# A change to a kernel

A Trainium2 kernel in raw Bass for eight cores. Each change is traced through the code before it is run; then its result is given, and at the end why.

## The inputs

The reference program's inputs, by name, type and shape, before any split over the cores:

~~~text
L0_attn_a_x: float32 [8, 2048, 1024]
L0_attn_a_W_in: float32 [1024, 4096]
L0_attn_a_conv_w: float32 [2048, 1, 4]
L0_attn_a_W_x: float32 [2048, 32]
L0_attn_a_W_dt: float32 [16, 2048]
L0_attn_a_b_dt: float32 [2048]
L0_attn_a_W_Bp: float32 [16, 2048]
L0_attn_a_D_param: float32 [2048]
L0_attn_a_W_out: float32 [2048, 1024]
L0_attn_b_W: float32 [2048, 1024]
L0_ffn_w_gate: int32 [3072, 1024]
L0_ffn_w_up: int32 [3072, 1024]
L0_ffn_w_down: int32 [1024, 3072]
~~~

## The kernel

This version passes the check below. Parts that the changes do not touch are left out, as marked.

~~~python
import math
import numpy as np
import ml_dtypes
import concourse.bass as bass
import concourse.mybir as mybir
from concourse.bass_utils import run_bass_kernel_spmd
F32 = mybir.dt.float32
BF16 = mybir.dt.bfloat16
I32 = mybir.dt.int32
AF = mybir.ActivationFunctionType
ALU = mybir.AluOpType
AX = mybir.AxisListType
P = 128
D = 1024
ND = 8
DI = 2048
NCI = 16
L = 2048
NT = 16
H = 3072
NH = 24
TCM = 512
NKM = L // TCM
NPAIR = NKM * 8
TCF = 512
NKF = L // TCF
EPS = 1e-5
BASE = 16512
TH_MIN = 1.0 - 2.0 * math.exp(-1e-4)
TH_MAX = 1.0 - 2.0 / math.e
def blocks(view, off, step, n, inner):
    return bass.AP(view.tensor, view.offset + off,
                   [list(view.ap[0]), [step, n], [1, inner]])
def build_nc():
    nc = bass.Bass("TRN2", target_bir_lowering=False)
    x_ext = nc.dram_tensor("x", [L, D], F32, kind="ExternalInput")
    w_in = nc.dram_tensor("w_in", [16 * P, 2048], F32, kind="ExternalInput")
    conv_wt = nc.dram_tensor("conv_wt", [P, 64], F32, kind="ExternalInput")
# ... lines 39 to 44 left out
    wgu_i = nc.dram_tensor("wgu_i", [H, 2048], I32, kind="ExternalInput")
    wd_i = nc.dram_tensor("wd_i", [H, D], I32, kind="ExternalInput")
    ident_e = nc.dram_tensor("ident", [P, P], BF16, kind="ExternalInput")
    mask_e = nc.dram_tensor("mask", [P, P], F32, kind="ExternalInput")
    out_ext = nc.dram_tensor("out", [L, D], F32, kind="ExternalOutput")
    xs1 = nc.dram_tensor("xs1", [L, D], F32)
    xs2 = nc.dram_tensor("xs2", [L, D], F32)
    xs3 = nc.dram_tensor("xs3", [L, D], F32)
    wgu_c = nc.dram_tensor("wgu_c", [H, 2048], BF16)
    wd_c = nc.dram_tensor("wd_c", [H, D], BF16)
    def sb(name, off, cols, dt, rows=P):
        return nc.alloc_sbuf_tensor_at(name, [rows, cols], dt, offset=off)
    ident = sb("ident_s", BASE, 128, BF16)
    mask = sb("mask_s", BASE + 256, 128, F32)
    convw = sb("convw", BASE + 768, 64, F32)
    dpar = sb("dpar", BASE + 1024, 16, F32)
    carry = sb("carry", BASE + 1088, 16, F32)
    eps = sb("eps", BASE + 1152, 4, F32)
# ... lines 63 to 65 left out
    bns = sb("bns", BASE + 1632, 24, F32)
    fmv = sb("fmv", BASE + 1728, 8, F32)
    fsd = sb("fsd", BASE + 1760, 8, F32)
    frstd = sb("frstd", BASE + 1792, 8, F32)
    fnmr = sb("fnmr", BASE + 1824, 8, F32)
# ... lines 71 to 79 left out
    F0 = BASE + 2560
    win = sb("win", F0, 32768, BF16)
    wout = sb("wout", F0 + 65536, 16384, BF16)
    xnt = [sb(f"xnt{i}", F0 + 98304 + i * 8192, 4096, BF16) for i in range(2)]
# ... lines 84 to 89 left out
    sz = [sb(f"sz{i}", F0 + 176192 + i * 2048, 1024, BF16) for i in range(2)]
    xnb = [sb(f"xnb{i}", F0 + 180288 + i * 2048, 1024, BF16) for i in range(2)]
    wx = sb("wx", F0 + 184384, NCI * 48, BF16)
    xp = sb("xp", F0 + 185920, 512, BF16, rows=48)
    wdb = sb("wdb", F0 + 186944, 2048, BF16, rows=48)
    xt = [sb(f"xt{i}", F0 + 191040 + i * 4096, 1024, F32) for i in range(4)]
# ... lines 96 to 123 stand in the diff
    d_mst = [S(f"d_mst{i}") for i in range(4)]
    d_wgc, d_wdc = S("d_wgc"), S("d_wdc")
    d_wgu = [S(f"d_wgu{i}") for i in range(8)]
    d_wd = [S(f"d_wd{i}") for i in range(8)]
    d_xr = [S(f"d_xr{i}") for i in range(3)]
    d_fst = [S(f"d_fst{i}") for i in range(3)]
# ... lines 130 to 133 left out
    m_tr, m_xcmm, m_cv, m_zmm = S("m_tr"), S("m_xcmm"), S("m_cv"), S("m_zmm")
    m_xp, m_db, m_wo = S("m_xp"), S("m_db"), S("m_wo")
    m_sd, m_xcev, m_u, m_sz, m_th, m_a = (S("m_sd"), S("m_xcev"), S("m_u"), S("m_sz"),
                                          S("m_th"), S("m_a"))
    m_init, m_wincast, m_mv, m_xn, m_xnt = (S("m_init"), S("m_wincast"), S("m_mv"), S("m_xn"),
                                            S("m_xnt"))
    m_xpe, m_ub, m_clip, m_scan, m_y, m_res = (S("m_xpe"), S("m_ub"), S("m_clip"), S("m_scan"),
                                               S("m_y"), S("m_res"))
    m_diag, m_g = S("m_diag"), S("m_g")
    f_mv, f_sd, f_xn, f_tr, f_xnt = S("f_mv"), S("f_sd"), S("f_xn"), S("f_tr"), S("f_xnt")
    f_umm, f_silu, f_h = S("f_umm"), S("f_silu"), S("f_h")
    f_dn, f_res = S("f_dn"), S("f_res")
    a_mv, a_sd, a_st, a_xn, a_tr, a_xnt = (S("a_mv"), S("a_sd"), S("a_st"), S("a_xn"),
                                           S("a_tr"), S("a_xnt"))
    a_kmm, a_vmm, a_kev, a_vev = S("a_kmm"), S("a_vmm"), S("a_kev"), S("a_vev")
# ... lines 149 to 160 stand in the diff
    stores = {}
    n_st = [0, 0, 0]
    for r, key in enumerate(ring):
# ... lines 164 to 166 left out
    def tile_of(f, c, tt):
        return (f * NKF + c) * 4 + tt
    def stored(f, c):
        out = {}
        for cc in range(c + 1):
            for tt in range(4):
# ... lines 173 to 180 stand in the diff
            if n >= 8:
                e.wait_ge(d_wgu[n % 8], 16 * (n // 8))
            e.dma_start(wgu[hi][:], wgu_c[hi * P:(hi + 1) * P, :]).then_inc(d_wgu[n % 8], 16)
        def load_down(f, hi):
            n = f * NH + hi
            if n >= 8:
                e.wait_ge(d_wd[n % 8], 16 * (n // 8))
            e.dma_start(wd[hi][:], wd_c[hi * P:(hi + 1) * P, :]).then_inc(d_wd[n % 8], 16)
        def load_x(f, kind, c, tt):
            r = ring_at[(f, kind, c, tt)]
# ... lines 191 to 204 stand in the diff
                load_x(f, "res", c, tt)
        def load_a(t):
            if t >= 3:
                e.wait_ge(a_xn, t - 2)
            e.dma_start(ar[t % 3][:], xs2[t * P:(t + 1) * P, :]).then_inc(d_ar[t % 3], 16)
        def load_core(q):
# ... lines 211 to 247 stand in the diff
            for tt in range(4):
                t = 4 * k + tt
                e.wait_ge(m_res, t + 1)
                e.dma_start(xs1[t * P:(t + 1) * P, :], xt[tt][:]).then_inc(d_mst[tt], 16)
# ... lines 252 to 267 stand in the diff
            load_x(0, "res", 3, tt)
        e.wait_ge(f_h, 4 * NH)
# ... lines 270 to 287 left out
        for hi in range(8):
# ... lines 289 to 292 left out
        for hi in range(8, NH):
            load_gate_up(1, hi)
        e.wait_ge(a_av, NT)
        for hi in range(NH):
# ... lines 297 to 303 left out
    def pe_program(e):
        def m_transpose(j, tt):
# ... lines 306 to 312 stand in the diff
                e.wait_ge(m_sz, 8 * (j - 1))
            for dj in range(ND):
                i = e.transpose(tb[4 + tt % 2][:, dj * P:(dj + 1) * P],
                                xnb[tt % 2][:, dj * P:(dj + 1) * P], ident[:])
            i.then_inc(m_tr, 1)
        def in_proj(k, slab, bank):
            for half in range(2):
                for dj in range(ND):
                    col = slab * 2048 + dj * 256 + half * P
# ... lines 322 to 325 left out
        def xc_pair(n):
            k, p = divmod(n, 8)
            if p == 0:
                e.wait_ge(m_xnt, 4 * k + 4)
                if k >= 2:
                    e.wait_ge(m_res, 4 * (k - 2) + 3)
            if k == 0:
                e.wait_ge(m_wincast, p + 1)
            if n >= 1:
                e.wait_ge(m_xcev, n)
            in_proj(k, p, 0).then_inc(m_xcmm, 1)
        def z_pair(n):
            k, p = divmod(n, 8)
            if k == 0:
                e.wait_ge(d_wz[p], 16)
            if n >= 1:
                e.wait_ge(m_sz, n)
            else:
                e.wait_ge(m_xnt, 8)
            in_proj(k, 8 + p, 4).then_inc(m_zmm, 1)
        def conv(n):
            k, p = divmod(n, 8)
            e.wait_ge(m_diag, n + 1)
            e.wait_ge(m_xcev, n + 1)
            if n >= 1:
                e.wait_ge(m_u, n)
            if p == 0 and k >= 2:
                e.wait_ge(m_res, 4 * (k - 2) + 4)
            for half in range(2):
                for hl in range(2):
                    for j in range(4):
                        col = ((half * 2 + hl) * 4 + j) * P
# ... lines 358 to 361 left out
        def x_proj(k):
            e.wait_ge(m_u, 8 * k + 8)
            if k == 0:
                e.wait_ge(d_wx, 16)
            else:
                e.wait_ge(m_th, 16 * k)
# ... lines 368 to 372 left out
        def dt_b(n, half):
            k, p = divmod(n, 8)
            ci = 2 * p + half
            if ci == 0:
                e.wait_ge(m_xpe, k + 1)
                if k == 0:
                    e.wait_ge(d_wdb, 32)
            if 2 * n + half:
                e.wait_ge(m_th, 2 * n + half)
                e.wait_ge(m_ub, 2 * n + half)
            e.matmul(psb[6], wdb[0:17, ci * P:(ci + 1) * P], xp[0:17, :], start=True, stop=True)
            e.matmul(psb[7], wdb[32:48, ci * P:(ci + 1) * P], xp[32:48, :],
                     start=True, stop=True).then_inc(m_db, 1)
        def out_proj(k, tt, c0, c1):
            t = 4 * k + tt
# ... lines 388 to 397 stand in the diff
                    e.wait_ge(m_res, t - 2)
            for ci in range(c0, c1):
                if tt == 0 and ci % 2 == 0:
                    e.wait_ge(m_g, 8 * k + ci // 2 + 1)
                for half in range(2):
                    i = e.matmul(psb[2 * (tt % 2) + half],
                                 yb[:, ci * TCM + tt * P:ci * TCM + (tt + 1) * P],
                                 wout[:, ci * D + half * 512:ci * D + (half + 1) * 512],
# ... lines 406 to 411 stand in the diff
            xc_pair(p)
            if p >= 1:
                conv(p - 1)
            if p == 6:
                m_transpose(1, 0)
                m_transpose(1, 1)
# ... lines 418 to 451 stand in the diff
                                    fxn[tt % 2][:, dj * P:(dj + 1) * P], ident[:])
                i.then_inc(f_tr, 1)
        def a_transpose(g):
            for t in (2 * g, 2 * g + 1):
# ... lines 456 to 458 left out
                else:
                    e.wait_ge(f_h, 4 * NH)
                for dj in range(ND):
                    i = e.transpose(tb[t % 2][:, dj * P:(dj + 1) * P],
                                    axn[t % 2][:, dj * P:(dj + 1) * P], ident[:])
                i.then_inc(a_tr, 1)
# ... lines 465 to 490 stand in the diff
                        e.wait_ge(f_res, t - 1)
                    elif c == NKF - 1:
                        e.wait_ge(f_res, tile_of(f, c, 0))
                    for hi in range(NH):
                        if tt == 0:
                            e.wait_ge(f_h, q0 + hi + 1)
                            if c == 0:
                                n = f * NH + hi
# ... lines 499 to 505 stand in the diff
                    if f == 0 and c == 3 and tt >= 1:
                        a_transpose(tt - 1)
# ... lines 508 to 539 left out
        def attention():
# ... lines 541 to 549 left out
            for it in range(NT + 2):
# ... lines 551 to 568 left out
                if 1 <= it <= NT:
                    q = it - 1
                    e.wait_ge(a_exp, q + 1)
                    for g in range((q + 8) // 8):
                        if q >= 1 and g == 0:
                            e.wait_ge(a_ptev, ptg[q - 1] + 1)
                        if g == 1:
# ... lines 576 to 582 stand in the diff
                                            probs[q % 2][:, ci * P:(ci + 1) * P], ident[:])
# ... lines 584 to 590 stand in the diff
                    if it >= 9:
                        e.wait_ge(a_ptev, ptg[it])
                    for dj in range(ND):
                        i = e.transpose(tb[7][:, dj * P:(dj + 1) * P],
                                        fxn[tt % 2][:, dj * P:(dj + 1) * P], ident[:])
                    i.then_inc(f_tr, 1)
                if it >= 2:
# ... lines 598 to 601 left out
                    for half in range(2):
                        for ci in range(q + 1):
                            i = e.matmul(psb[4 + half], probt[q % 2][:, ci * P:(ci + 1) * P],
# ... lines 605 to 621 stand in the diff
                e.wait_ge(m_cv, n - 1)
                e.wait_ge(m_diag, n)
            e.copy(blocks(xcr[n % 2][:], 4, 520, 2, TCM), ps_s[:, 0:1024]).then_inc(m_xcev, 1)
        def u_out(n):
# ... lines 626 to 631 left out
            e.activation(u[:, 2 * p * TCM:2 * (p + 1) * TCM], ps_s[:, 1024:2048], AF.Silu
                         ).then_inc(m_u, 1)
        def th_out(n, half):
# ... lines 635 to 639 left out
            e.activation(th[n % 2][:, half * TCM:(half + 1) * TCM], psb[6], AF.Tanh, scale=0.5
                         ).then_inc(m_th, 1)
        def z_out(n):
# ... lines 643 to 645 left out
            e.activation(sz[n % 2][:], ps_s[:, 2048:3072], AF.Silu).then_inc(m_sz, 1)
        def decay(n):
# ... lines 648 to 657 stand in the diff
        for p in range(8):
            xc_out(p)
# ... lines 660 to 664 left out
        for n in range(NPAIR):
            k, p = divmod(n, 8)
            if k + 1 < NKM and p >= 2:
                u_out(n + 6)
            th_out(n, 0)
# ... lines 670 to 684 stand in the diff
            e.wait_ge(a_mv, g + 1)
            e.activation(asd[:, 2 * g:2 * g + 2], blocks(amv[:], 4 * g + 1, 2, 2, 1), AF.Sqrt,
                         bias=eps[:, 0:1]).then_inc(a_sd, 1)
        def store(f, c, tt):
            r = ring_at[(f, "res", c, tt)]
            t = c * 4 + tt
            e.wait_ge(f_res, tile_of(f, c, tt) + 1)
            dst = xs2 if f == 0 else out_ext
# ... lines 693 to 708 stand in the diff
                        a_sqrt(tt)
                    store(f, c, tt)
        def attention():
            for c in range(NKF):
                if 1 <= c <= 2:
                    a_sqrt(2 * c + 3)
                for j in range(8):
# ... lines 716 to 718 left out
                    e.copy(vt[:, tt * 1024 + half * 512:tt * 1024 + (half + 1) * 512],
                           psb[2 + b % 6]).then_inc(a_vev, 1)
                    if c <= 1 and j == 1:
                        a_sqrt(2 * c + 4)
            for it in range(NT + 2):
                if it < NT:
# ... lines 725 to 729 left out
                        e.wait_ge(a_ptr, ptg[q - 1])
                    e.activation(probs[q % 2][:, 0:width], ps_s[:, sbase:sbase + width], AF.Exp,
# ... lines 732 to 738 stand in the diff
                    q = it - 1
                    e.wait_ge(d_cr[q % 9], 16 * (q // 9 + 1))
                    e.activation(cr[q % 9][:], cr[q % 9][:], AF.Identity, bias=anmr[:, q:q + 1],
                                 scale=aonepr[:, q:q + 1]).then_inc(a_xpn, 1)
                if it >= 2:
# ... lines 744 to 751 stand in the diff
    def dve_program(e):
        def mean_var(tiles, outs):
            for j in range(2):
                for half in range(2):
                    e.bn_stats(bns[:, j * 12 + half * 6:j * 12 + half * 6 + 6],
                               tiles[j][:, half * 512:(half + 1) * 512])
            e.drain()
# ... lines 759 to 774 stand in the diff
            if n >= 2:
                e.wait_ge(m_tr, n - 1)
            e.tensor_scalar(xnb[tt % 2][:], xt[tt][:], frstd[:, tt:tt + 1], fnmr[:, tt:tt + 1],
                            op0=ALU.mult, op1=ALU.add).then_inc(m_xn, 1)
        def m_evac(j, tt):
            e.wait_ge(m_tr, 4 * j + tt + 1)
            e.tensor_copy(blocks(xnt[j % 2][:], tt * P, TCM, ND, P), tb[4 + tt % 2]
                          ).then_inc(m_xnt, 1)
        def w_cast(g):
            e.wait_ge(d_win[g % 4], 16 * (g // 4 + 1))
            e.tensor_copy(win[:, g * 2048:(g + 1) * 2048], win_stage[g % 4][:]
                          ).then_inc(m_wincast, 1)
        def xp_out(k):
            e.wait_ge(m_xp, k + 1)
            e.tensor_copy(xp[0:16, :], psb[6][0:16, :])
            e.tensor_copy(xp[32:48, :], psb[6][32:48, :]).then_inc(m_xpe, 1)
        def ub_out(n, half):
# ... lines 792 to 794 left out
            if half == 0:
                e.wait_ge(m_u, n + 1)
                if n >= 2:
                    e.wait_ge(m_g, n - 1)
            e.tensor_mul(ub[n % 2][:, half * TCM:(half + 1) * TCM],
                         u[:, ci * TCM:(ci + 1) * TCM], psb[7]).then_inc(m_ub, 1)
        def clip(n):
            e.wait_ge(m_th, 2 * n + 2)
            e.tensor_scalar(th[n % 2][:], th[n % 2][:], TH_MIN, TH_MAX, op0=ALU.max, op1=ALU.min
                            ).then_inc(m_clip, 1)
        def scan(n):
# ... lines 806 to 809 left out
            e.drain()
# ... lines 811 to 816 left out
            e.drain()
# ... lines 818 to 824 left out
        def m_residual(k, tt):
            t = 4 * k + tt
            e.wait_ge(d_x[tt], 16 * X_RES[k])
            e.wait_ge(m_wo, t + 1)
            for half in range(2):
# ... lines 830 to 835 stand in the diff
                e.wait_ge(d_xr[r % 3], 16 * (r // 3 + 1))
            mean_var([xr[r % 3] for r in rs],
                     [fmv[:, 2 * tt:2 * tt + 2] for tt in (2 * gi, 2 * gi + 1)]).then_inc(f_mv, 1)
        def inv_sd(mv, sdt, rs, nm, c0, n):
            e.reciprocal(rs[:, c0:c0 + n], sdt[:, c0:c0 + n])
            e.drain()
# ... lines 842 to 853 stand in the diff
                e.tensor_scalar(fxn[j][:], xr[r % 3][:], frstd[:, tt:tt + 1], fnmr[:, tt:tt + 1],
                                op0=ALU.mult, op1=ALU.add).then_inc(f_xn, 1)
# ... lines 856 to 862 stand in the diff
            ts = (2 * g, 2 * g + 1)
            for t in ts:
                e.wait_ge(d_ar[t % 3], 16 * (t // 3 + 1))
            mean_var([ar[t % 3] for t in ts], [amv[:, 2 * t:2 * t + 2] for t in ts]
                     ).then_inc(a_mv, 1)
        def a_norm(g):
            e.wait_ge(a_sd, g + 1)
            inv_sd(amv, asd, arstd, anmr, 2 * g, 2)
            e.tensor_scalar_add(aonepr[:, 2 * g:2 * g + 2], arstd[:, 2 * g:2 * g + 2], 1.0)
            e.drain()
            for t in (2 * g, 2 * g + 1):
# ... lines 874 to 880 stand in the diff
            for t in (2 * g, 2 * g + 1):
                e.wait_ge(a_tr, t + 1)
                if t == 0:
                    e.wait_ge(f_umm, 4 * NH)
                e.tensor_copy(blocks(axnt[:], t * P, 2048, ND, P), tb[t % 2]).then_inc(a_xnt, 1)
# ... lines 886 to 896 left out
        def ffn(f):
            for c in range(NKF):
                q0 = (f * NKF + c) * NH
# ... lines 900 to 912 stand in the diff
                            f_norm(f, c + 1, hi // 8)
                        if hi in (8, 16):
# ... lines 915 to 937 left out
        def attention():
# ... lines 939 to 956 left out
            for it in range(NT + 2):
                if it < NT:
                    q = it
                    width = (q + 1) * P
# ... lines 961 to 966 stand in the diff
                    e.reduce_max(nmax[:, q:q + 1], ps_s[:, sbase:sbase + width], axis=AX.X,
                                 negate=True).then_inc(a_nmax, 1)
                if 1 <= it <= NT:
                    q = it - 1
                    for g in range((q + 8) // 8):
# ... lines 972 to 975 left out
                        e.tensor_copy(probt[q % 2][:, g * 1024:g * 1024 + cnt * P],
                                      tb[6 + g][:, 0:cnt * P]).then_inc(a_ptev, 1)
                    e.reciprocal(recip[:, q:q + 1], rsum[:, q:q + 1])
                if it >= 2:
# ... lines 980 to 982 left out
                    e.drain()
# ... lines 984 to 988 left out
                if it == 5:
                    for tt in (0, 2):
                        e.drain()
# ... lines 992 to 1018 stand in the diff
                e.tensor_copy(dst, blocks(convw[:], 0, 4, NCI, 4))
                e.drain()
# ... lines 1021 to 1042 stand in the diff
        w_cast(7)
        m_evac(1, 0)
        m_norm(1, 2)
        m_evac(1, 1)
        m_norm(1, 3)
        m_evac(1, 2)
        m_evac(1, 3)
        xp_out(0)
        for k in range(NKM):
            for p in range(8):
                n = 8 * k + p
# ... lines 1054 to 1083 stand in the diff
    def pool_program(e):
        def keep(n):
            p = n % 8
            e.wait_ge(m_xcev, n + 1)
# ... lines 1088 to 1090 left out
        def taps(n):
# ... lines 1092 to 1099 left out
            e.tensor_mul(blocks(diag[n % 2][:], 0, P, 16, P), one, each).then_inc(m_diag, 1)
        def gated(n):
# ... lines 1102 to 1110 left out
            e.tensor_mul(yb[:, 2 * p * TCM:2 * (p + 1) * TCM], th[n % 2][:], sz[n % 2][:]
                         ).then_inc(m_g, 1)
# ... lines 1113 to 1119 stand in the diff
            taps(p)
            if p in (3, 5):
# ... lines 1122 to 1124 left out
        for g in range(4):
            e.dma_start(wout[:, g * 4096:(g + 1) * 4096], w_out[:, g * 4096:(g + 1) * 4096]
                        ).then_inc(d_wout, 16)
        for n in range(NPAIR):
            if n + 7 < NPAIR - 8:
# ... lines 1130 to 1140 stand in the diff
            for dj in range(ND):
                e.dma_start(wt[halfw][:, dj * 1024:(dj + 1) * 1024],
                            wt_at[dj * P:(dj + 1) * P, halfw * 1024:(halfw + 1) * 1024]
# ... lines 1144 to 1153 left out
def kernel(L0_attn_a_x, L0_attn_a_W_in, L0_attn_a_conv_w, L0_attn_a_W_x,
# ... lines 1155 to 1163 left out
    conv_wt = np.ascontiguousarray(
# ... lines 1165 to 1180 left out
    wgu_i = np.ascontiguousarray(np.concatenate(
        [np.asarray(w, np.int32).reshape(NH, P, ND, P).transpose(0, 3, 2, 1).reshape(NH, P, 1024)
         for w in (L0_ffn_w_gate, L0_ffn_w_up)], axis=2).reshape(H, 2048))
    wd_i = np.ascontiguousarray(np.asarray(L0_ffn_w_down, np.int32).T)
    ident = np.eye(P).astype(ml_dtypes.bfloat16)
    mask = np.where(np.tril(np.ones((P, P), bool)), 0.0,
# ... lines 1187 to 1199 left out
~~~

## The check

Each version is built for the chip and then run in the instruction-level simulator with its race detector on. The run must end, and the outputs must be finite and agree with the reference within bounds. A version can fail by a data race, a semaphore race, a deadlock, NaN or inf, wrong values, a read of memory that it has not written, or a refusal by the build. The simulator fills memory that was never written with NaN and refuses most reads of bytes that still belong to an earlier tile. The race detector takes semaphore waits and drains, with what follows from them, as order. Queue order serves between TensorE's matmuls and transposes, except in the row-tile case below; on another engine it does not order a compute instruction's write after an earlier compute instruction's read, whatever the distance. It also counts as data races, when nothing orders them, two engines on one PSUM bank and 32-partition quadrant, reads included; two matmuls from different row tiles of one tiling mode into one bank and quadrant; and two Pool instructions in which different Q7 cores both read or both write the same 16 partitions, the cores being counted from each operand's start partition. A wait on an engine's compute instruction covers its earlier compute instructions. Most reads of SBUF or PSUM bytes last written under another tensor's name are refused, padding included.

## Change 1, to the kernel above

~~~diff
--- before.py
+++ after.py
@@ -96,28 +96,31 @@
     win_stage = [sb(f"win_stage{i}", F0 + o, 2048, F32)
                  for i, o in enumerate((131072, 139264, 147456, 155648))]
     wgu = [sb(f"wgu{i}", F0 + i * 4096, 2048, BF16) for i in range(NH)]
-    wd = [sb(f"wd{i}", F0 + 98304 + i * 2048, 1024, BF16) for i in range(NH)]
-    hsb = sb("hsb", F0 + 147456, 12288, BF16)
-    fxnt = [sb(f"fxnt{i}", F0 + 172032 + i * 8192, 4096, BF16) for i in range(2)]
-    fxn = [sb(f"fxn{i}", F0 + 188416 + i * 2048, 1024, BF16) for i in range(2)]
-    gs = [sb(f"gs{i}", F0 + 192512 + i * 2048, 512, F32) for i in range(2)]
-    xr = [sb(f"xr{i}", F0 + 196608 + i * 4096, 1024, F32) for i in range(3)]
+    fxnt = xnt
+    wd = [sb(f"wd{i}", F0 + 114688 + i * 2048, 1024, BF16) for i in range(NH)]
+    hsb = [sb(f"hsb{i}", F0 + (163840 if i < 8 else 168000) + i * 1024, 512, BF16)
+           for i in range(NH)]
+    gs = [sb(f"gs{i}", F0 + 172032 + i * 2048, 512, F32) for i in range(2)]
+    fxn = [sb(f"fxn{i}", F0 + 192576 + i * 2048, 1024, BF16) for i in range(2)]
+    xr = [sb(f"xr{i}", F0 + 196672 + i * 4096, 1024, F32) for i in range(3)]
     wt = [sb(f"wt{i}", F0 + i * 16384, 8192, BF16) for i in range(2)]
     axnt = sb("axnt", F0 + 32768, 16384, BF16)
     kt = sb("kt", F0 + 65536, 16384, BF16)
-    vt = sb("vt", F0 + 98304, 16384, BF16)
-    probs = [sb(f"probs{i}", F0 + 131072 + i * 4096, 2048, BF16) for i in range(2)]
-    probt = [sb(f"probt{i}", F0 + 139264 + i * 4096, 2048, BF16) for i in range(2)]
-    ar = [sb("ar0", F0 + 180224, 1024, F32), sb("ar1", F0 + 184320, 1024, F32),
-          sb("ar2", F0 + 192512, 1024, F32)]
-    axn = [sb(f"axn{i}", F0 + 188416 + i * 2048, 1024, BF16) for i in range(2)]
-    cr = [sb(f"cr{i}", F0 + 147456 + i * 4096, 1024, F32) for i in range(6)] + ar
+    vt = sb("vt", F0 + 114688, 16384, BF16)
+    probs = [sb(f"probs{i}", F0 + 147456 + i * 4096, 2048, BF16) for i in range(2)]
+    probt = [sb(f"probt{i}", F0 + 155648 + i * 4096, 2048, BF16) for i in range(2)]
+    ar = [sb("ar0", F0 + 106496, 1024, F32), sb("ar1", F0 + 110592, 1024, F32),
+          sb("ar2", F0 + 172032, 1024, F32)]
+    axn = [sb(f"axn{i}", F0 + 192576 + i * 2048, 1024, BF16) for i in range(2)]
+    cr = [sb(f"cr{i}", F0 + o, 1024, F32)
+          for i, o in enumerate((163840, 167936, 176192, 180288, 184384, 188480))] + ar
     ps_s = nc.alloc_psum_tensor("ps_s", [P, 4096], F32)
     psb = [ps_s[:, i * 512:(i + 1) * 512] for i in range(8)]
     tb = [psb[i].bitcast(BF16) for i in range(8)]
     def S(name):
         return nc.alloc_semaphore(name)
-    d_const, d_wx, d_wdb, d_wout = S("d_const"), S("d_wx"), S("d_wdb"), S("d_wout")
+    d_const, d_mask, d_wx, d_wdb, d_wout = (S("d_const"), S("d_mask"), S("d_wx"), S("d_wdb"),
+                                           S("d_wout"))
     d_win = [S(f"d_win{i}") for i in range(4)]
     d_wz = [S(f"d_wz{i}") for i in range(8)]
     d_x = [S(f"d_x{i}") for i in range(4)]
@@ -149,12 +152,15 @@
     a_sc, a_nmax, a_exp, a_xpn = S("a_sc"), S("a_nmax"), S("a_exp"), S("a_xpn")
     a_ptr, a_ptev, a_av, a_x3 = S("a_ptr"), S("a_ptev"), S("a_av"), S("a_x3")
     ptg = [sum((q + 8) // 8 for q in range(qi)) for qi in range(NT + 1)]
+    def normed_in(f, c):
+        return c in ((2, 3), (1, 2, 3))[f]
+    LN2 = 8
+    def ln_of(f, c, tt):
+        return (LN2 + c * 4 if f else (c - 2) * 4) + tt
     ring = []
     for f in range(2):
-        if f == 0:
-            ring += [(f, "ln", 0, tt) for tt in range(4)]
         for c in range(NKF):
-            if c + 1 < NKF:
+            if normed_in(f, c + 1):
                 ring += [(f, "ln", c + 1, tt) for tt in range(4)]
             ring += [(f, "res", c, tt) for tt in range(4)]
     ring_at = {key: r for r, key in enumerate(ring)}
@@ -173,8 +179,8 @@
                 r = ring_at[(f, "res", cc, tt)]
                 out[r % 3] = stores[(f, "res", cc, tt)]
         return sorted(out.items())
-    X_LN = (1, 2, 3, 5)
-    X_RES = (4, 6, 7, 8)
+    X_LN = (1, 2, 3, 5, 7, 9)
+    X_RES = (4, 6, 8, 10)
     def sp_program(e):
         def load_gate_up(f, hi):
             n = f * NH + hi
@@ -191,14 +197,14 @@
             if r >= 3:
                 pf, pkind, pc, ptt = ring[r - 3]
                 if pkind == "ln":
-                    e.wait_ge(f_xn, tile_of(pf, pc, ptt) + 1)
+                    e.wait_ge(f_xn, ln_of(pf, pc, ptt) + 1)
                 else:
                     e.wait_ge(d_fst[r % 3], 16 * stores[ring[r - 3]])
             t = c * 4 + tt
             src = xs1 if f == 0 else xs3
             e.dma_start(xr[r % 3][:], src[t * P:(t + 1) * P, :]).then_inc(d_xr[r % 3], 16)
         def load_chunk(f, c):
-            if c + 1 < NKF:
+            if normed_in(f, c + 1):
                 for tt in range(4):
                     load_x(f, "ln", c + 1, tt)
             for tt in range(4):
@@ -211,37 +217,35 @@
             if q >= 9:
                 e.wait_ge(d_ast[q % 9], 16 * (q // 9))
             if q in (9, 10, 11, 12):
-                e.wait_ge(f_xn, 16 + q - 9 + 1)
+                e.wait_ge(f_xn, LN2 + q - 9 + 1)
             e.dma_start(cr[q % 9][:], xs2[q * P:(q + 1) * P, :]).then_inc(d_cr[q % 9], 16)
-        e.dma_start(ident[:], ident_e[:]).then_inc(d_const, 16)
-        e.dma_start(convw[:], conv_wt[:]).then_inc(d_const, 16)
+        for tt in range(2, 4):
+            e.dma_start(xt[tt][:], x_ext[tt * P:(tt + 1) * P, :]).then_inc(d_x[tt], 16)
         e.dma_start(dpar[:], d_par[:]).then_inc(d_const, 16)
-        e.dma_start(mask[:], mask_e[:]).then_inc(d_const, 16)
         for g in range(8):
             if g >= 4:
                 e.wait_ge(m_wincast, g - 3)
             e.dma_start(win_stage[g % 4][:], w_in[g * P:(g + 1) * P, :]).then_inc(d_win[g % 4], 16)
+        e.dma_start(mask[:], mask_e[:]).then_inc(d_mask, 16)
         for k in range(NKM):
-            if k + 2 < NKM:
-                for tt in range(4):
-                    if k == 0:
-                        e.wait_ge(m_xn, 4 + tt + 1)
-                    else:
-                        e.wait_ge(d_mst[tt], 16 * k)
-                    t = 4 * (k + 2) + tt
-                    e.dma_start(xt[tt][:], x_ext[t * P:(t + 1) * P, :]).then_inc(d_x[tt], 16)
             for tt in range(4):
-                if k + 2 < NKM:
-                    e.wait_ge(m_xn, 4 * (k + 2) + tt + 1)
+                if k == 0:
+                    e.wait_ge(m_xn, 4 + tt + 1)
                 else:
                     e.wait_ge(d_mst[tt], 16 * k)
+                t = 4 * ((k + 2) % 4) + tt
+                src = x_ext if k < 2 else xs1
+                e.dma_start(xt[tt][:], src[t * P:(t + 1) * P, :]).then_inc(d_x[tt], 16)
+            for tt in range(4):
+                e.wait_ge(m_xn, 4 * (k + 2) + tt + 1)
                 t = 4 * k + tt
                 e.dma_start(xt[tt][:], x_ext[t * P:(t + 1) * P, :]).then_inc(d_x[tt], 16)
-            if k == NKM - 1:
+            if k == 2:
                 e.wait_ge(m_xcmm, NPAIR)
                 e.wait_ge(d_wgc, 16 * NH)
                 for hi in range(8):
                     load_gate_up(0, hi)
+            elif k == 3:
                 e.wait_ge(m_zmm, NPAIR)
                 for hi in range(8, 16):
                     load_gate_up(0, hi)
@@ -252,16 +256,13 @@
         e.wait_ge(m_wo, NT)
         e.wait_ge(m_res, NT)
         e.wait_ge(m_g, NPAIR)
-        for tt in range(4):
-            e.wait_ge(d_mst[tt], 16 * NKM)
-        for tt in range(3):
-            load_x(0, "ln", 0, tt)
         for hi in range(16, NH):
             load_gate_up(0, hi)
-        load_x(0, "ln", 0, 3)
         e.wait_ge(d_wdc, 16 * NH)
         for hi in range(NH):
             load_down(0, hi)
+        for tt in range(4):
+            e.wait_ge(d_mst[tt], 16 * NKM)
         for c in range(NKF - 1):
             load_chunk(0, c)
         for tt in range(3):
@@ -306,7 +307,7 @@
             n = 4 * j + tt
             e.wait_ge(m_xn, n + 1)
             if n == 0:
-                e.wait_ge(d_const, 16 * 4)
+                e.wait_ge(d_const, 16 * 3)
             if n >= 2:
                 e.wait_ge(m_xnt, n - 1)
             if j >= 2:
@@ -388,10 +389,12 @@
             if c0 == 0:
                 if t == 0:
                     e.wait_ge(d_wout, 16 * 4)
-                if tt == 0:
-                    e.wait_ge(m_xcev, min(8 * k + 16, NPAIR))
+                if tt < 2 and k == NKM - 1:
+                    e.wait_ge(f_h, 7 + tt)
+                elif tt == 0:
+                    e.wait_ge(m_xcev, 8 * k + 16)
                 elif tt == 1:
-                    e.wait_ge(m_u, min(8 * k + 16, NPAIR))
+                    e.wait_ge(m_u, 8 * k + 16)
                 if tt >= 2:
                     e.wait_ge(m_res, t - 1)
                 elif t >= 4:
@@ -406,6 +409,27 @@
                                  start=(ci == 0), stop=(ci == NCI - 1))
             if c1 == NCI:
                 i.then_inc(m_wo, 1)
+        def gate_up(f, c, hi):
+            q = (f * NKF + c) * NH + hi
+            if c == 0:
+                n = f * NH + hi
+                e.wait_ge(d_wgu[n % 8], 16 * (n // 8 + 1))
+            if f == 0 and c == 0:
+                if hi == 0:
+                    e.wait_ge(m_xnt, 20)
+                if hi in (0, 1):
+                    e.wait_ge(m_res, 11 + hi)
+                elif hi in (8, 9):
+                    e.wait_ge(m_res, 15 + hi - 8)
+            if q >= 2:
+                e.wait_ge(f_h, q - 1)
+            for gu in range(2):
+                for dj in range(ND):
+                    col = gu * 1024 + dj * P
+                    i = e.matmul(psb[2 * (hi % 2) + gu], wgu[hi][:, col:col + P],
+                                 fxnt[c % 2][:, dj * 512:(dj + 1) * 512],
+                                 start=(dj == 0), stop=(dj == ND - 1))
+            i.then_inc(f_umm, 1)
         for tt in range(4):
             m_transpose(0, tt)
         for p in range(8):
@@ -418,34 +442,39 @@
         m_transpose(1, 2)
         m_transpose(1, 3)
         conv(7)
+        z_pair(0)
         x_proj(0)
         for k in range(NKM):
             for p in range(8):
                 n = 8 * k + p
                 dt_b(n, 0)
-                z_pair(n)
+                if n == 0:
+                    xc_pair(8)
+                else:
+                    z_pair(n)
                 dt_b(n, 1)
                 if k + 1 < NKM:
-                    xc_pair(n + 8)
+                    if n:
+                        xc_pair(n + 8)
                     if p >= 1:
                         conv(n + 7)
+                else:
+                    gate_up(0, 0, p)
             if k + 1 < NKM:
                 conv(8 * k + 15)
-            if k + 2 < NKM:
-                m_transpose(k + 2, 0)
-                m_transpose(k + 2, 1)
+            m_transpose(k + 2, 0)
+            m_transpose(k + 2, 1)
             out_proj(k, 0, 0, 14)
             if k + 1 < NKM:
                 x_proj(k + 1)
-            if k + 2 < NKM:
-                m_transpose(k + 2, 2)
-                m_transpose(k + 2, 3)
+            m_transpose(k + 2, 2)
+            m_transpose(k + 2, 3)
             out_proj(k, 0, 14, NCI)
             for tt in range(1, 4):
                 out_proj(k, tt, 0, NCI)
         def f_transpose(f, c, gi):
             for tt in (2 * gi, 2 * gi + 1):
-                n = tile_of(f, c, tt)
+                n = ln_of(f, c, tt)
                 e.wait_ge(f_xn, n + 1)
                 for dj in range(ND):
                     i = e.transpose(tb[4 + tt][:, dj * P:(dj + 1) * P],
@@ -465,26 +494,22 @@
         def ffn(f):
             for c in range(NKF):
                 q0 = (f * NKF + c) * NH
-                e.wait_ge(f_xnt, tile_of(f, c, 3) + 1)
-                for hi in range(NH):
-                    if c == 0:
-                        n = f * NH + hi
-                        e.wait_ge(d_wgu[n % 8], 16 * (n // 8 + 1))
-                    if q0 + hi >= 2:
-                        e.wait_ge(f_h, q0 + hi - 1)
-                    for gu in range(2):
-                        for dj in range(ND):
-                            col = gu * 1024 + dj * P
-                            i = e.matmul(psb[2 * (hi % 2) + gu], wgu[hi][:, col:col + P],
-                                         fxnt[c % 2][:, dj * 512:(dj + 1) * 512],
-                                         start=(dj == 0), stop=(dj == ND - 1))
-                    i.then_inc(f_umm, 1)
-                    if c + 1 < NKF and hi in (7, 15):
+                if normed_in(f, c) or f == 1:
+                    e.wait_ge(f_xnt, ln_of(f, c, 3) + 1)
+                else:
+                    e.wait_ge(m_xnt, 20 + 4 * c)
+                for hi in range(8 if f == 0 and c == 0 else 0, NH):
+                    gate_up(f, c, hi)
+                    if normed_in(f, c + 1) and hi in (7, 15):
                         if hi == 7 and tile_of(f, c, 0):
                             e.wait_ge(f_res, tile_of(f, c, 0))
                         f_transpose(f, c + 1, hi // 8)
-                if c + 1 < NKF:
-                    e.wait_ge(f_xnt, tile_of(f, c + 1, 3) + 1)
+                if normed_in(f, c + 1):
+                    e.wait_ge(f_xnt, ln_of(f, c + 1, 3) + 1)
+                elif f == 0 and c == 0:
+                    e.wait_ge(m_xnt, 24)
+                    e.wait_ge(m_th, 2 * NPAIR)
+                    e.wait_ge(m_ub, 2 * NPAIR)
                 for tt in range(4):
                     t = tile_of(f, c, tt)
                     if tt >= 2:
@@ -499,7 +524,7 @@
                                 e.wait_ge(d_wd[n % 8], 16 * (n // 8 + 1))
                         for half in range(2):
                             i = e.matmul(psb[4 + 2 * (tt % 2) + half],
-                                         hsb[:, hi * 512 + tt * P:hi * 512 + (tt + 1) * P],
+                                         hsb[hi][:, tt * P:(tt + 1) * P],
                                          wd[hi][:, half * 512:(half + 1) * 512],
                                          start=(hi == 0), stop=(hi == NH - 1))
                     i.then_inc(f_dn, 1)
@@ -576,7 +601,7 @@
                             if q >= 9:
                                 e.wait_ge(a_ptev, ptg[q])
                             if q <= 10:
-                                e.wait_ge(f_xnt, 16 + min(q - 6, 4) if q < 10 else 20)
+                                e.wait_ge(f_xnt, LN2 + min(q - 6, 4))
                         last = min(q + 1, g * 8 + 8)
                         for ci in range(g * 8, last):
                             i = e.transpose(tb[6 + g][:, (ci - g * 8) * P:(ci - g * 8 + 1) * P],
@@ -584,7 +609,7 @@
                         i.then_inc(a_ptr, 1)
                 if 7 <= it <= 10:
                     tt = it - 7
-                    n = 16 + tt
+                    n = LN2 + tt
                     e.wait_ge(f_xn, n + 1)
                     if tt >= 1:
                         e.wait_ge(f_xnt, n)
@@ -605,17 +630,15 @@
                                          vt[:, ci * 1024 + half * 512:ci * 1024 + (half + 1) * 512],
                                          start=(ci == 0), stop=(ci == q))
                     i.then_inc(a_av, 1)
-        f_transpose(0, 0, 0)
-        f_transpose(0, 0, 1)
         ffn(0)
         attention()
         e.wait_ge(a_x3, NT)
         ffn(1)
     def act_program(e):
         def m_sqrt(j):
-            e.wait_ge(m_mv, j + 1)
+            e.wait_ge(m_mv, 2 * j + 2)
             e.activation(fsd[:, 0:4], blocks(fmv[:], 1, 2, 4, 1), AF.Sqrt, bias=eps[:, 0:1]
-                         ).then_inc(m_sd, 1)
+                         ).then_inc(m_sd, 2)
         def xc_out(n):
             e.wait_ge(m_xcmm, n + 1)
             if n >= 2:
@@ -648,10 +671,25 @@
             e.wait_ge(m_clip, n + 1)
             e.activation(th[n % 2][:], th[n % 2][:], AF.Ln, scale=-math.e / 2, bias=ehalf[:, 0:1]
                          ).then_inc(m_a, 1)
+        def gate_out(f, c, hi):
+            q = (f * NKF + c) * NH + hi
+            e.wait_ge(f_umm, q + 1)
+            if q >= 2:
+                e.wait_ge(f_h, q - 1)
+            e.activation(gs[hi % 2][:], psb[2 * (hi % 2)], AF.Silu, scale=1.0 / 127.0
+                         ).then_inc(f_silu, 1)
+        for tt in range(2):
+            e.dma_start(xt[tt][:], x_ext[tt * P:(tt + 1) * P, :]).then_inc(d_x[tt], 16)
+        e.dma_start(ident[:], ident_e[:]).then_inc(d_const, 16)
+        e.dma_start(convw[:], conv_wt[:]).then_inc(d_const, 16)
+        e.wait_ge(m_init, 1)
+        for g in range(2):
+            e.wait_ge(m_mv, g + 1)
+            e.activation(fsd[:, 2 * g:2 * g + 2], blocks(fmv[:], 4 * g + 1, 2, 2, 1), AF.Sqrt,
+                         bias=eps[:, 0:1]).then_inc(m_sd, 1)
         for tt in range(4):
-            e.dma_start(xt[tt][:], x_ext[tt * P:(tt + 1) * P, :]).then_inc(d_x[tt], 16)
-        e.wait_ge(m_init, 1)
-        m_sqrt(0)
+            e.wait_ge(m_tr, tt + 1)
+            e.copy(blocks(xnt[0][:], tt * P, TCM, ND, P), tb[4 + tt % 2]).then_inc(m_xnt, 1)
         for tt in range(4):
             e.wait_ge(m_xn, tt + 1)
             e.dma_start(xt[tt][:], x_ext[(4 + tt) * P:(5 + tt) * P, :]).then_inc(d_x[tt], 16)
@@ -670,15 +708,17 @@
             z_out(n)
             th_out(n, 1)
             decay(n)
-            if k + 2 < NKM and p == 3:
+            if p == 3:
                 m_sqrt(k + 2)
-            if k + 1 < NKM:
+            if k + 1 == NKM:
+                gate_out(0, 0, p)
+            else:
                 xc_out(n + 8)
                 if p == 7:
                     u_out(n + 7)
                     u_out(n + 8)
         def f_sqrt(f, c, gi):
-            e.wait_ge(f_mv, (f * NKF + c) * 2 + gi + 1)
+            e.wait_ge(f_mv, ln_of(f, c, 0) // 2 + gi + 1)
             e.activation(fsd[:, 2 * gi:2 * gi + 2], blocks(fmv[:], 4 * gi + 1, 2, 2, 1), AF.Sqrt,
                          bias=eps[:, 0:1]).then_inc(f_sd, 1)
         def a_sqrt(g):
@@ -693,16 +733,11 @@
             e.dma_start(dst[t * P:(t + 1) * P, :], xr[r % 3][:]).then_inc(d_fst[r % 3], 16)
         def ffn(f):
             for c in range(NKF):
-                q0 = (f * NKF + c) * NH
-                for hi in range(NH):
-                    e.wait_ge(f_umm, q0 + hi + 1)
-                    if hi >= 2:
-                        e.wait_ge(f_h, q0 + hi - 1)
-                    elif f == 1 and c == 0 and hi == 0:
+                for hi in range(8 if f == 0 and c == 0 else 0, NH):
+                    if f == 1 and c == 0 and hi == 0:
                         e.wait_ge(d_ast[8], 16)
-                    e.activation(gs[hi % 2][:], psb[2 * (hi % 2)], AF.Silu, scale=1.0 / 127.0
-                                 ).then_inc(f_silu, 1)
-                    if c + 1 < NKF and hi in (3, 11):
+                    gate_out(f, c, hi)
+                    if normed_in(f, c + 1) and hi in (3, 11):
                         f_sqrt(f, c + 1, hi // 8)
                 for tt in range(4):
                     if f == 0 and c == 3:
@@ -732,7 +767,7 @@
                                  bias=nmax[:, q:q + 1], accum_out=rsum[:, q:q + 1]
                                  ).then_inc(a_exp, 1)
                 if it == 6:
-                    e.wait_ge(f_mv, 10)
+                    e.wait_ge(f_mv, LN2 // 2 + 2)
                     e.activation(fsd[:, 0:4], blocks(fmv[:], 1, 2, 4, 1), AF.Sqrt, bias=eps[:, 0:1]
                                  ).then_inc(f_sd, 2)
                 if 1 <= it <= NT:
@@ -744,8 +779,6 @@
                     q = it - 2
                     e.wait_ge(a_x3, q + 1)
                     e.dma_start(xs3[q * P:(q + 1) * P, :], cr[q % 9][:]).then_inc(d_ast[q % 9], 16)
-        f_sqrt(0, 0, 0)
-        f_sqrt(0, 0, 1)
         ffn(0)
         attention()
         ffn(1)
@@ -759,16 +792,14 @@
             for j in range(2):
                 i = e.bn_aggr(outs[j], bns[:, j * 12:j * 12 + 12])
             return i
-        def m_stats(j):
-            for tt in range(4):
+        def m_stats(j, g):
+            for tt in (2 * g, 2 * g + 1):
                 e.wait_ge(d_x[tt], 16 * X_LN[j])
-            for g in (0, 2):
-                i = mean_var(xt[g:g + 2], [fmv[:, 2 * tt:2 * tt + 2] for tt in (g, g + 1)])
-                e.drain()
-            e.memset(bns[:, 0:1], 0.0).then_inc(m_mv, 1)
-        def m_rstd(j):
-            e.wait_ge(m_sd, j + 1)
-            inv_sd(fmv, fsd, frstd, fnmr, 0, 4)
+            mean_var(xt[2 * g:2 * g + 2], [fmv[:, 2 * tt:2 * tt + 2] for tt in (2 * g, 2 * g + 1)]
+                     ).then_inc(m_mv, 1)
+        def m_rstd(j, g, n):
+            e.wait_ge(m_sd, 2 * j + g + n // 2)
+            inv_sd(fmv, fsd, frstd, fnmr, 2 * g, n)
             e.drain()
         def m_norm(j, tt):
             n = 4 * j + tt
@@ -830,6 +861,9 @@
                 part = xt[tt][:, half * 512:(half + 1) * 512]
                 i = e.tensor_add(part, part, psb[2 * (tt % 2) + half])
             i.then_inc(m_res, 1)
+        def hidden(f, c, hi):
+            e.wait_ge(f_silu, (f * NKF + c) * NH + hi + 1)
+            e.tensor_mul(hsb[hi][:], gs[hi % 2][:], psb[2 * (hi % 2) + 1]).then_inc(f_h, 1)
         def f_stats(f, c, gi):
             rs = [ring_at[(f, "ln", c, 2 * gi + j)] for j in range(2)]
             for r in rs:
@@ -842,12 +876,12 @@
             return e.scalar_tensor_tensor(nm[:, c0:c0 + n], blocks(mv[:], 2 * c0, 2, n, 1), -1.0,
                                           rs[:, c0:c0 + n], op0=ALU.mult, op1=ALU.mult)
         def f_norm(f, c, gi):
-            e.wait_ge(f_sd, (f * NKF + c) * 2 + gi + 1)
+            e.wait_ge(f_sd, ln_of(f, c, 0) // 2 + gi + 1)
             inv_sd(fmv, fsd, frstd, fnmr, 2 * gi, 2)
             e.drain()
             for j in range(2):
                 tt = 2 * gi + j
-                t = tile_of(f, c, tt)
+                t = ln_of(f, c, tt)
                 r = ring_at[(f, "ln", c, tt)]
                 if t >= 2:
                     e.wait_ge(f_tr, t - 1)
@@ -856,7 +890,7 @@
         def f_evac(f, c, gi):
             for j in range(2):
                 tt = 2 * gi + j
-                e.wait_ge(f_tr, tile_of(f, c, tt) + 1)
+                e.wait_ge(f_tr, ln_of(f, c, tt) + 1)
                 e.tensor_copy(blocks(fxnt[c % 2][:], tt * P, 512, ND, P), tb[4 + tt]
                               ).then_inc(f_xnt, 1)
         def a_stats(g):
@@ -874,7 +908,7 @@
                 if t >= 2:
                     e.wait_ge(a_tr, t - 1)
                 else:
-                    e.wait_ge(f_tr, 16)
+                    e.wait_ge(f_tr, LN2)
                 e.tensor_scalar(axn[t % 2][:], ar[t % 3][:], arstd[:, t:t + 1], anmr[:, t:t + 1],
                                 op0=ALU.mult, op1=ALU.add).then_inc(a_xn, 1)
         def a_evac(g):
@@ -900,13 +934,11 @@
                 if f == 1 and c == 0:
                     for s in range(6):
                         e.wait_ge(d_ast[s], 16 * 2)
-                for hi in range(NH):
-                    e.wait_ge(f_silu, q0 + hi + 1)
+                for hi in range(8 if f == 0 and c == 0 else 0, NH):
                     if hi == 0 and q0:
                         e.wait_ge(f_dn, tile_of(f, c, 0))
-                    e.tensor_mul(hsb[:, hi * 512:(hi + 1) * 512], gs[hi % 2][:],
-                                 psb[2 * (hi % 2) + 1]).then_inc(f_h, 1)
-                    if c + 1 < NKF:
+                    hidden(f, c, hi)
+                    if normed_in(f, c + 1):
                         if hi in (2, 10):
                             f_stats(f, c + 1, hi // 8)
                         if hi in (5, 13):
@@ -961,6 +993,8 @@
                     sbase = (q % 2) * 1024 if q <= 7 else 0
                     nsl = (width + 511) // 512
                     e.wait_ge(a_sc, q + 1)
+                    if q == 0:
+                        e.wait_ge(d_mask, 16)
                     diag = ps_s[:, sbase + q * P:sbase + (q + 1) * P]
                     e.tensor_add(diag, diag, mask[:])
                     e.drain()
@@ -992,27 +1026,36 @@
                         mean_var(cr[tt:tt + 2], [fmv[:, 2 * j:2 * j + 2] for j in (tt, tt + 1)]
                                  ).then_inc(f_mv, 1)
                 if it == 6:
-                    e.wait_ge(f_sd, 10)
+                    e.wait_ge(f_sd, LN2 // 2 + 2)
                     inv_sd(fmv, fsd, frstd, fnmr, 0, 4)
                     e.drain()
                 if 6 <= it <= 9:
                     tt = it - 6
                     if tt >= 2:
-                        e.wait_ge(f_tr, 16 + tt - 1)
+                        e.wait_ge(f_tr, LN2 + tt - 1)
                     else:
                         e.wait_ge(a_tr, 16)
                     e.tensor_scalar(fxn[tt % 2][:], cr[tt][:], frstd[:, tt:tt + 1],
                                     fnmr[:, tt:tt + 1], op0=ALU.mult, op1=ALU.add).then_inc(f_xn, 1)
                 if 7 <= it <= 10:
                     tt = it - 7
-                    e.wait_ge(f_tr, 16 + tt + 1)
+                    e.wait_ge(f_tr, LN2 + tt + 1)
                     e.tensor_copy(blocks(fxnt[0][:], tt * P, 512, ND, P), tb[7]).then_inc(f_xnt, 1)
         e.memset(eps[:], EPS)
         e.memset(ehalf[:], math.e / 2)
         e.memset(carry[:], 0.0)
         e.memset(halo[:], 0.0)
-        e.memset(xp[0:32, :], 1.0)
-        e.wait_ge(d_const, 16 * 4)
+        e.memset(xp[0:32, :], 1.0).then_inc(m_init, 1)
+        m_stats(0, 0)
+        e.drain()
+        m_stats(0, 1)
+        m_rstd(0, 0, 2)
+        m_norm(0, 0)
+        m_norm(0, 1)
+        m_rstd(0, 1, 2)
+        m_norm(0, 2)
+        m_norm(0, 3)
+        e.wait_ge(d_const, 16 * 3)
         for hl in range(2):
             dst = blocks(whl[:], 4 * hl, 8, NCI, 4)
             if hl == 0:
@@ -1021,22 +1064,13 @@
             else:
                 e.tensor_sub(dst, blocks(convw[:], 0, 4, NCI, 4), blocks(whl[:], 0, 8, NCI, 4)
                              ).then_inc(m_init, 1)
-        m_stats(0)
-        w_cast(0)
-        m_rstd(0)
-        m_norm(0, 0)
-        m_norm(0, 1)
-        m_evac(0, 0)
-        m_norm(0, 2)
-        m_evac(0, 1)
-        m_norm(0, 3)
-        m_evac(0, 2)
-        m_evac(0, 3)
-        for g in range(1, 5):
+        for g in range(5):
             w_cast(g)
-        m_stats(1)
+        m_stats(1, 0)
+        e.drain()
+        m_stats(1, 1)
         w_cast(5)
-        m_rstd(1)
+        m_rstd(1, 0, 4)
         m_norm(1, 0)
         m_norm(1, 1)
         w_cast(6)
@@ -1054,30 +1088,27 @@
                 ub_out(n, 0)
                 ub_out(n, 1)
                 clip(n)
-                if k + 2 < NKM:
-                    if p == 2:
-                        m_stats(k + 2)
-                    elif p == 4:
-                        m_rstd(k + 2)
-                        m_norm(k + 2, 0)
-                        m_norm(k + 2, 1)
+                if p == 2:
+                    m_stats(k + 2, 0)
+                    e.drain()
+                    m_stats(k + 2, 1)
+                elif p == 4:
+                    m_rstd(k + 2, 0, 4)
+                    m_norm(k + 2, 0)
+                    m_norm(k + 2, 1)
                 scan(n)
-            if k + 2 < NKM:
-                m_evac(k + 2, 0)
-                m_norm(k + 2, 2)
-                m_evac(k + 2, 1)
-                m_norm(k + 2, 3)
+                if k + 1 == NKM:
+                    hidden(0, 0, p)
+            m_evac(k + 2, 0)
+            m_norm(k + 2, 2)
+            m_evac(k + 2, 1)
+            m_norm(k + 2, 3)
             if k + 1 < NKM:
                 xp_out(k + 1)
-            if k + 2 < NKM:
-                m_evac(k + 2, 2)
-                m_evac(k + 2, 3)
+            m_evac(k + 2, 2)
+            m_evac(k + 2, 3)
             for tt in range(4):
                 m_residual(k, tt)
-        for gi in range(2):
-            f_stats(0, 0, gi)
-            f_norm(0, 0, gi)
-            f_evac(0, 0, gi)
         ffn(0)
         attention()
         ffn(1)
@@ -1113,7 +1144,7 @@
         e.dma_start(wx[:], w_x[:]).then_inc(d_wx, 16)
         e.dma_start(wdb[0:17, :], w_dt[:]).then_inc(d_wdb, 16)
         e.dma_start(wdb[32:48, :], w_bp[:]).then_inc(d_wdb, 16)
-        e.wait_ge(m_init, 1)
+        e.wait_ge(m_init, 2)
         for p in range(8):
             if p >= 1:
                 keep(p - 1)
@@ -1130,11 +1161,13 @@
                 keep(n + 7)
             if n + 8 < NPAIR:
                 taps(n + 8)
-            if n < NH:
-                e.dma_start(wgu_c[n * P:(n + 1) * P, :], wgu_i[n * P:(n + 1) * P, :]
-                            ).then_inc(d_wgc, 16)
-                e.dma_start(wd_c[n * P:(n + 1) * P, :], wd_i[n * P:(n + 1) * P, :]
-                            ).then_inc(d_wdc, 16)
+            for hi in range(2 * n, min(2 * n + 2, 2 * NH)):
+                if hi < NH:
+                    e.dma_start(wgu_c[hi * P:(hi + 1) * P, :], wgu_i[hi * P:(hi + 1) * P, :]
+                                ).then_inc(d_wgc, 16)
+                else:
+                    lo = (hi - NH) * P
+                    e.dma_start(wd_c[lo:lo + P, :], wd_i[lo:lo + P, :]).then_inc(d_wdc, 16)
             gated(n)
         e.wait_ge(f_umm, 4 * NH)
         for halfw in range(2):
~~~

### Trace

1. Hunks in order.
- Layout: `fxnt = xnt`; `wd`, `hsb`, `gs`, `fxn`, `xr`, `vt`, `probs`, `ar`, `cr` move; `hsb` becomes 24 tensors; `d_mask` is added.
- `normed_in`, `ln_of`, `LN2`: f=0 normalises only chunks 2 and 3 inside the FFN.
- `X_LN`, `X_RES`: two more loads per `xt` slot.
- SP: loads 2 and 3 of x stay, mask moves, k=2 and 3 reload `xs1`; gate/up loads 0..7 move to k=2; the `d_mst` waits move below `load_down`.
- PE: `gate_up(0, 0, p)` runs during k=3 on banks 0..3; `z_pair(0)` and `xc_pair(8)` each move earlier; `m_transpose` runs for j=4, 5.
- ACT: initial loads, `xnt[0]` evacuation, `gate_out`, split square roots.
- DVE: split statistics, `hidden`, evacuations for j=4, 5.
- Pool: casts two per n; waits `m_init` 2.
- Attention: constants 16 become `LN2`.

2. Space. `xr` ends at F0+196672+12288 = F0+208960. F0 = 16512+2560 = 19072, so the end is 228032, against 229376. `wd` ends at 114688+49152 = 163840. `hsb[0..7]` covers 163840..172032, `gs` 172032..176128, `hsb[8..23]` 176192..192576, `fxn` 192576..196672. No two FFN tensors overlap, and the sum fits.

3. Loads of `xt`. Per slot: the first load is 1, ACT's second is 2, then SP gives 3, 4 for k=0, 5, 6 for k=1, 7, 8 for k=2 and 9, 10 for k=3. `X_LN = (1, 2, 3, 5, 7, 9)` and `X_RES = (4, 6, 8, 10)` agree. For k=2 the source is `xs1` tiles 0..3, stored at k=0; `e.wait_ge(d_mst[tt], 16 * k)` asks 32, which includes those stores. For k=3, 48 covers tiles 4..7.

4. Start-up statistics. `m_mv` is 1 and 2 for j=0, then two per j; `m_sqrt(j)` waits 2j+2. `m_sd` is 1, 2, then +2. `m_rstd(0,0,2)` waits 0+0+1 = 1, `m_rstd(0,1,2)` waits 2, `m_rstd(1,0,4)` waits 4. Between halves an `e.drain()` guards `bns`. The drain inside the next `mean_var` stands between `m_norm`'s reads of `frstd` and their next overwrite. These close.

5. Can `m_xnt` be met by two writers? ACT gives 1..4, DVE from 5 on. PE's `xc_pair(0)` waits `m_xnt` 4 before `m_transpose(1, 0)`, and DVE's first evacuation waits `m_tr` 5. The increments are ordered.
`d_const` totals three DMAs (dpar, ident, convw), and every wait asks for all 48. That closes too.

6. PSUM at k=3. `gate_up` hi=0 takes banks 0, 1, last used by out_proj tile 10; `e.wait_ge(m_res, 11 + hi)` asks 11. hi=1 asks 12 for banks 2, 3 and tile 11. From hi=2, `f_h >= q - 1` frees the pair. `out_proj(3,0)` waits `f_h` 7, which is hi=6 on banks 0, 1; `out_proj(3,1)` waits 8. hi=8 and 9 wait `m_res` 15 and 16. Transposes use banks 4 and 5 after `m_sz` 8*(j-1) = 32. Closed.

7. `fxnt[0]` is `xnt[0]`, filled by `m_evac(4, ...)`, up to `m_xnt` 20; `gate_up` at hi=0 waits 20. `xnt[1]` is refilled for j=5 only after `m_tr` 21, behind every k=3 `z_pair` on PE. Chunk 1 waits 20+4 = 24. Both match.

8. Does SP hang at k=2? It waits `m_xn` 20, given by `m_norm(4, 3)` at the end of DVE's k=2, which needs `m_tr` from PE's `m_transpose(4, 1)`, before `out_proj`. Then `m_xcmm` 32 (`xc_pair(31)`, same k) and `d_wgc` 384, whose last casts are issued by Pool at n=11. Nothing there waits for SP's later stores. No cycle shows.

9. `hsb[0..7]` and `gs` written during k=3. The tensors at 163840..176192 are in left-out lines 84 to 89, so their names are not shown. The first writes follow `f_umm`, which follows all PE work through `conv(31)`; on the printed lines nothing contradicts this.

10. `hsb[8..23]` lies over printed tensors: `sz` 176192, `xnb` 180288, `wx` 184384, `xp`, `wdb` 186944..191040, then `xt[0]` 191040..195136. `sz` is last read by Pool's `gated(31)`; `out_proj` waits `m_g`. `xnb`, `wx`, `xp` and `wdb` are read by PE before `f_umm` 9. The end deserves numbers: `hsb[22]` is 168000+22528 = 190528..191552 and `hsb[23]` is 191552..192576. So 1536 bytes of `xt[0]` are overwritten by the FFN in chunk 0.

11. Who reads `xt[0]` last? At k=3, tt=0 SP issues `e.dma_start(xs1[t * P:(t + 1) * P, :], xt[tt][:]).then_inc(d_mst[tt], 16)` for tile 12, after `m_res` 13. It takes `d_mst[0]` from 48 to 64. Is that 64 waited before `hidden(0, 0, 22)`?
- DVE: `hidden` waits `f_silu` 23; the loop around it has only the `f_dn` wait, skipped since q0=0.
- ACT: `gate_out` waits `f_umm` 23 and `f_h` 21.
- PE: `gate_up(0, 0, 22)` waits `d_wgu[6]` at 16*(22//8+1) = 48 and `f_h` 21.
- SP: `load_gate_up(0, 22)` waits `d_wgu[6]` 32, after `m_wo`, `m_res`, `m_g`. The wait `e.wait_ge(d_mst[tt], 16 * NKM)` now stands after `load_down`, so it gates `load_chunk` and what SP issues after it, not the loads before.
No chain contains `d_mst` 64.

12. Could the shared SP queue order it, since the load of `wgu[22]` is issued after the store? The Trainium skill's DMA page says completion is not FIFO per issuing engine, and that the order an author has is the completion semaphore. `d_wgu[6]` counts its own DMAs, not the store. Thus the store's read of `xt[0]` and DVE's write of `hsb[22]` and `hsb[23]` are unordered. Before the change, `hsb` ended at 172032 and the `d_mst` wait preceded the later loads, so removing the wait and moving `hsb` expose this together.

13. Remaining places. `fxn` over `xt[0]` and `xt[1]` is written from chunk 1 after `d_xr`, loaded below the `d_mst` waits. `xr` over `xt[1..3]` is loaded after them. `ar0` and `ar1` lie in `fxnt[1]`, `ar2` in `gs`, and SP waits `f_h` 4*NH before attention. `d_mask` is waited at q=0. The `f_*` counts with `LN2` = 8 agree: `f_mv` and `f_sd` reach 4, then 6. `load_core`'s left-out waits cannot be judged.

14. Weighing. Counts, banks and space agree. One fault stands: DVE writes to `hsb[22..23]` in chunk 0 against the DMA reading `xt[0]` for tile 12. In time the store very likely finishes first, so values would be right, but the detector goes by order, and none exists on any printed line. The forecast is a data race.

Verdict before the run: it fails with a data race (chance of passing: 13 in 100).

### Result

The version passed the check. It also gave the right result on a Trainium2 chip.

## Why change 1 passed

A near version read memory that it had not written, or went out of bounds:

~~~text
RuntimeError: Attempt to read data for sbuf tensor fxnt0_119 (id: 82) accessed memory that's potentially conflicting with
  - xnt0_68 (line 56, 
~~~

From that version to this one:

~~~diff
--- before.py
+++ after.py
@@ -97,5 +97,5 @@
                  for i, o in enumerate((131072, 139264, 147456, 155648))]
     wgu = [sb(f"wgu{i}", F0 + i * 4096, 2048, BF16) for i in range(NH)]
-    fxnt = [sb(f"fxnt{i}", F0 + 98304 + i * 8192, 4096, BF16) for i in range(2)]
+    fxnt = xnt
     wd = [sb(f"wd{i}", F0 + 114688 + i * 2048, 1024, BF16) for i in range(NH)]
     hsb = [sb(f"hsb{i}", F0 + (163840 if i < 8 else 168000) + i * 1024, 512, BF16)
~~~

Two rules bear on the case, and the near version tests only the first. The first is the check's: most reads of SBUF or PSUM bytes last written under another tensor's name are refused. For f=0, chunks 0 and 1 are no longer normalised in the FFN. `m_evac` writes them with `e.tensor_copy(blocks(xnt[j % 2][:], ...` for j=4 and 5, and `gate_up` reads `fxnt[c % 2]`. `fxnt = xnt` makes both one tensor. The near version allocated `fxnt` apart at the same F0 + 98304, and the message names `fxnt0_119` against `xnt0_68`; the reader is likely `gate_up(0, 0, 0)`.

The second rule covers the closest overlap. `hsb[22]` and `hsb[23]` cover 1536 bytes of `xt[0]`, which the SP store of tile 12 reads. DVE's write there follows `f_silu`, `f_umm` and PE's wait for 48 on `d_wgu[6]` (then `d_wgu[7]`). Those loads are issued on SP after the store. The DMA page says that within one queue of one engine, when a later descriptor completes, an earlier one has finished reading. Store and load both have 128 partitions, so both use all 16 engines. The check says only of compute instructions that a wait on an engine's compute instruction covers its earlier compute instructions; that the detector takes the DMA page's order for SP's DMAs is likely, not shown.

The trace in hindsight. Step 12 went wrong. It took "completion is not FIFO per issuing engine" as settling every hazard, but the loss shown there is a later DMA on fewer engines. Here the earlier DMA only reads `xt[0]`, and the same page grants that its reading has finished. Both DMAs move 128 rows, so `load_gate_up(0, 22)` places its descriptors on all 16 rings behind the store, and PE waits for the full count. Step 11 printed that chain and dismissed it because it lacks `d_mst`. Step 14's "none exists on any printed line" is therefore false. The race it names is not in the passing version.

Step 7 said that `fxnt[0]` is `xnt[0]` and matched the counts 20 and 24, but did not say that the shared name is what makes the read legal. Step 1 is wrong in a detail without effect: SP's loads of x tiles 2 and 3 do not stay, they are new there, moved from ACT.

To carry over. When a buffer is laid over the source of a DMA still being read, check whether a later DMA on the same queue and the same 16 engines is waited for in full: by the DMA page that covers the earlier read. For bytes that an earlier DMA writes, the page's rule is to wait for that DMA's own semaphore. When a reader moves to bytes that another stage writes, check that both use one tensor name.
